# A change to a kernel

A Trainium2 kernel in raw Bass for eight cores. Each change is traced through the code before it is run; then its result is given, and at the end why.

## The inputs

From the reference program:

~~~python
kernel_name = 'mk_sandwich_d1_jaxref_4096_87aedc'
def setup_inputs(seed: int = 0):
    np.random.seed(seed)
    _w = jnp.asarray
    def _L0_attn_setup():
        import jax, jax.numpy as jnp
        import numpy as np
        BLOCK_H = 32
        BLOCK_W = 32
        N_FEAT = 4096
        K_FEAT = 4096
        key = jax.random.key(seed)
        k1, k2, k3 = jax.random.split(key, 3)
        data = jax.random.normal(k1, (4, 1024, K_FEAT), dtype=jnp.float32)
        weight = jax.random.normal(k2, (N_FEAT, K_FEAT), dtype=jnp.float32) * 0.02
        nb, kb = (N_FEAT // BLOCK_H, K_FEAT // BLOCK_W)
        block_pattern = jax.random.randint(k3, (nb, kb), 0, 2, dtype=jnp.int32)
        mask = jnp.repeat(jnp.repeat(block_pattern, BLOCK_H, axis=0), BLOCK_W, axis=1)
        return {'data': data, 'weight': weight, 'mask': mask}
    _L0_attn_in = _L0_attn_setup()
    def _L0_ffn_setup():
        import jax, jax.numpy as jnp
        import numpy as np
        N_EXPERTS = 28
        TOP_K = 2
        RANK = 8
        LORA_ALPHA = 16
        SCALING = LORA_ALPHA / RANK
        TEMP = 1.0
        key = jax.random.key(seed)
        ks = jax.random.split(key, 5)
        B, S, D_IN, D_OUT = (4, 2048, 4096, 4096)
        x = jax.random.normal(ks[0], (B, S, D_IN), dtype=jnp.float32)
        base_W = jax.random.normal(ks[1], (D_OUT, D_IN), dtype=jnp.float32) * (1.0 / np.sqrt(D_IN))
        gate_W = jax.random.normal(ks[2], (N_EXPERTS, D_IN), dtype=jnp.float32) * (1.0 / np.sqrt(D_IN))
        lora_A = jax.random.normal(ks[3], (N_EXPERTS, RANK, D_IN), dtype=jnp.float32) * (1.0 / np.sqrt(D_IN))
        lora_B = jax.random.normal(ks[4], (N_EXPERTS, D_OUT, RANK), dtype=jnp.float32) * 0.01
        return {'x': x, 'base_W': base_W, 'gate_W': gate_W, 'lora_A': lora_A, 'lora_B': lora_B}
    _L0_ffn_in = _L0_ffn_setup()
    _d = {
        "L0_attn_data": _L0_attn_in["data"],
        "L0_attn_weight": _L0_attn_in["weight"],
        "L0_attn_mask": _L0_attn_in["mask"],
        "L0_ffn_base_W": _L0_ffn_in["base_W"],
        "L0_ffn_gate_W": _L0_ffn_in["gate_W"],
        "L0_ffn_lora_A": _L0_ffn_in["lora_A"],
        "L0_ffn_lora_B": _L0_ffn_in["lora_B"],
    }
    _x0 = _d["L0_attn_data"]
    _d["L0_attn_data"] = jax.random.normal(jax.random.fold_in(jax.random.key(seed), 1), (1, 16384, 4096), dtype=_x0.dtype)
    del _x0
    return _d
~~~

## The kernel

This version passes the check below. Parts that the changes do not touch are left out, as marked.

~~~python
import numpy as np
import ml_dtypes
import concourse.bass as bass
import concourse.mybir as mybir
from concourse.bass_utils import run_bass_kernel_spmd
F32 = mybir.dt.float32
BF16 = mybir.dt.bfloat16
I32 = mybir.dt.int32
AF = mybir.ActivationFunctionType
ALU = mybir.AluOpType
AX = mybir.AxisListType
NEG_BIG = -1e30
EPS = 1e-5
RSQRT_SEED = 1597463007.0
D = 4096
T = 2048
NT = 16
KC = 32
SW = 512
NW = 256
NE = 28
R = 8
ER = NE * R
AGW = ER + NE
SCALING = 2.0
SLOT = 16 * SW
G0 = list(range(0, 8))
G1 = list(range(8, 16))
ALL = G0 + G1
BANKS = 8
NARROW = 4
C0W = NW + 2
class Job:
    def __init__(self, n0, nw, col, pieces, tiles, sub=4):
        self.n0 = n0
        self.nw = nw
        self.col = col
        self.pieces = pieces
        self.tiles = tiles
        self.subs = [tiles[i:i + sub] for i in range(0, len(tiles), sub)]
# ... lines 41 to 63 left out
JA, AG_ITEM, JB = jobs()
LAST_ITEM = JB[-2].pieces[1][0]
MISC_SLOT = 3
LAST_SLOT = 4
def places():
    last_misc = JA[8].pieces[0][0]
    slot_of = [MISC_SLOT, 0, 1, 2]
    for item in range(NARROW, LAST_ITEM):
        if item <= last_misc:
            slot_of.append([MISC_SLOT, 0, 1, 2][(item - NARROW) % 4])
        else:
            ages = {w: max(i for i in range(item) if slot_of[i] == w) for w in range(3)}
            slot_of.append(min(ages, key=ages.get))
    slot_of.append(LAST_SLOT)
    assert slot_of[last_misc] == MISC_SLOT
# ... lines 79 to 84 left out
PLACE, LAST_MISC = places()
PACE = {2: (7, 11), 3: (7, 15), 4: (6, 11), 5: (6, 15), 6: (5, 11), 7: (5, 15)}
NCA = 10
NCB = 8
FIRST = """k0 0.0 n0 1.0 n1 2.0 3.0 n2 0.1 4.0 n3 1.1 5.0 n4 2.1 6.0 n5 3.1 7.0 n6 4.1 8.0
# ... lines 90 to 93 left out
BEHIND = ({1: [0], 2: [1], 3: [2], 4: [3], 5: [4], 6: [5], 7: [6, 7]},
          {3: [8], 4: [9], 5: [10], 6: [11, 12], 7: [13], 8: [14], 9: [15]})
def steps():
# ... lines 97 to 110 left out
    for job in JA[9:]:
        for sub in job.subs[-2:]:
            yield "a", job, sub
            for t in BEHIND[0].get(n, []):
                yield "th", None, [t]
            n += 1
# ... lines 117 to 119 left out
    for job in JB[:8]:
        for sub in job.subs[:2]:
            if job is JB[0]:
                yield "tg", None, sub
            yield "b", job, sub
            for t in BEHIND[1].get(n, []):
                yield "th", None, [t]
            n += 1
# ... lines 128 to 141 left out
def narrow(job):
    return job.nw < SW
def direct(job):
    return job in JB[-2:]
# ... lines 146 to 156 left out
        for kind, job, tiles in steps():
            if kind == "cw":
                self.unit_free.append([("cv", 1)])
            elif kind == "mn":
                self.unit_free.append([("cd", tiles[0] + 1)])
            elif kind == "th":
                for _ in range(4):
                    ev += 1
                    self.unit_free.append([("ev", ev)])
                self.rows_done[kind, tiles[0]] = ev
            elif kind == "tg":
                ev += 1
                self.unit_free.append([("ev", ev)])
                for t in tiles:
                    self.rows_done[kind, t] = ev
            elif kind == "h":
                hu += 1
                self.unit_free.append([("hu", hu)])
                if tiles[0] in (G0[-1], G1[-1]):
                    self.item_free[AG_ITEM[job]] = ("hs", hu)
            else:
                for t in tiles:
                    ev += 1
                    m += 1
                    self.unit_free.append([("ev", ev)])
                    if job is JA[0]:
                        self.unit_free[-1].append(("xs", t + 1))
                    self.out_of[kind, job.n0, t] = ev
                    st += 1
                    if not direct(job):
                        self.store_of[kind, t] = st - 1
                    self.sub_done[kind, t] = ev
                    self.mm_of[kind, job.n0, t] = m
                if tiles[-1] == job.tiles[-1]:
                    if len(job.pieces) == 2:
                        first += 1
                        self.item_free[job.pieces[0][0]] = ("ra", first)
                    self.item_free[job.pieces[-1][0]] = ("mm", m)
                    self.jobs_out[kind, job.n0, tiles[-1]] = m
CNT = Count()
def units_of(what, of=None):
    out, n = {}, 0
    for kind, job, tiles in steps():
        if kind == what and (of is None or job is of):
            out[tiles[0]] = n
        n += (4 if kind == "th" else
              1 if kind in ("tg", "cw", "mn") else len(tiles))
    return out
MEAN_UNIT = units_of("mn")
CW_UNIT = units_of("cw")[0]
FIRST_UNIT = units_of("a", JA[0])
SQUARES = {121: [0, 1], 122: [2, 3], 123: [4], 124: [5], 125: [6, 7], 126: [8],
           127: [9], 128: [10, 11, 12, 13], 131: [14, 15], 132: [16, 17], 133:
           [18, 19], 135: [20], 136: [21], 137: [22], 138: [23], 139: [24],
           140: [25], 141: [26, 27], 142: [28], 143: [29], 157: [32], 158:
           [33], 159: [34], 160: [35], 161: [36], 162: [37], 163: [38], 164:
           [39], 165: [40], 166: [41], 167: [42], 168: [43], 169: [44], 170:
           [45], 171: [46], 172: [47], 173: [48], 174: [49], 175: [50], 176:
           [51], 177: [52], 178: [53], 179: [54], 180: [55], 181: [56], 182:
           [57], 183: [58], 184: [59], 185: [60], 186: [61], 187: [62], 188:
           [63]}
SQUARES_TH = {2: [30, 31]}
def host_layouts(W, mask, baseW, gateW, loraA, loraB):
    f = np.float32
    wp = W.reshape(8, SW, 128, 32).transpose(0, 2, 3, 1)
    wt0 = np.ones((128, KC, C0W), dtype=f)
    wt0[:, :, 0:NW] = wp[0][:, :, 0:NW]
    wtn = np.stack([wp[j // 2][:, :, j % 2 * NW:(j % 2 + 1) * NW]
                    for j in range(1, NARROW)])
    wtw = wp[2:].reshape(6, 128, 2, 16, SW).transpose(0, 2, 1, 3, 4)
    mk = mask.reshape(8, 16, 32, 128, 32).transpose(0, 3, 1, 2, 4)
    bw = baseW.reshape(8, SW, 2, 16, 128).transpose(0, 2, 4, 3, 1)
    agf = np.concatenate([loraA.reshape(ER, D).T, gateW.T], axis=1)
    ag = agf.reshape(KC, 128, AGW).transpose(1, 0, 2)
    lbf = np.zeros((256, D), dtype=f)
    lbf[:ER] = loraB.transpose(0, 2, 1).reshape(ER, D)
    lb = lbf.reshape(2, 128, 8, SW).transpose(2, 1, 0, 3)
    idm = np.asarray(np.eye(128).astype(ml_dtypes.bfloat16))
    c = np.ascontiguousarray
    return dict(wt0=wt0.reshape(128, KC * C0W),
                wtn=c(wtn, dtype=f).reshape(NARROW - 1, 128, 32 * NW),
                wtw=c(wtw, dtype=f).reshape(6, 2, 128, 16 * SW),
                mk=c(mk, dtype=np.int32).reshape(8, 128, 16 * 1024),
                bw=c(bw, dtype=f).reshape(8, 2, 128, 16 * SW),
                ag=c(ag, dtype=f).reshape(128, KC * AGW),
                lb=c(lb, dtype=f).reshape(8, 128, 2 * SW),
                id=idm)
def build(nc, io):
    x_ap, xp_ap, y_ap = io["x"], io["xp"], io["y"]
    wt0, wtn, wtw, mk, bw = io["wt0"], io["wtn"], io["wtw"], io["mk"], io["bw"]
    ag, lb, id_ap = io["ag"], io["lb"], io["id"]
    stg = {"a": nc.dram_tensor("stga", [NT, 128, D], BF16).ap(),
           "b": nc.dram_tensor("stgb", [NT, 128, D], BF16).ap()}
    x1s = nc.dram_tensor("x1s", [NT, 128, D], BF16).ap()
    from contextlib import ExitStack
    st_ = ExitStack()
    sb = lambda name, shape, dt: st_.enter_context(nc.sbuf_tensor(name, shape, dt))
    sem = lambda name: st_.enter_context(nc.semaphore(name))
    pair = lambda n: [sem(n + "0"), sem(n + "1")]
    xT = sb("xT", [128, NT * D], BF16)
    ring = sb("ring", [128, 3 * SLOT], BF16)
    misc = sb("misc", [128, 12288], BF16)
    evs = sb("evs", [128, 2 * 1024], BF16)
    reg = sb("reg", [128, 4096], BF16)
    ident = sb("ident", [128, 128], BF16)
    ones = sb("ones", [128, 128], BF16)
    diag = misc[:, 12032:12288]
    junk = sb("junk", [128, 1024], BF16)
    acol = sb("acol", [128, NT * NCA], F32)
    qcol = sb("qcol", [128, NT * NCA], F32)
    bm = sb("bm", [128, 128], F32)
    msum = sb("msum", [128, 128], F32)
    bst = sb("bst", [128, 48], F32)
    sst = sb("sst", [128, 640], F32)
    ps = [st_.enter_context(nc.psum_tensor(f"ps{i}", [128, 512], F32))
          for i in range(BANKS)]
    off = {}
    cur = 0
    for name, n in (("mv", 4), ("v1", 4), ("hv", 4), ("t4", 4), ("xs", NT),
                    ("nm0", NT), ("xv", 4 * NT), ("vy", 4), ("rr", 4), ("asum", 4), ("qsum", 4), ("mu", 4),
                    ("mrA", NT), ("fr", 1), ("rB", NT),
                    ("mrB", NT), ("lg", 4 * NE), ("m8", 32), ("i1", 8),
                    ("i2", 8), ("z1", NE), ("z2", NE), ("k1", 4 * NE),
                    ("k2", 4 * NE)):
        off[name] = cur
        cur += n
    assert cur <= 640
    gx = sb("gx", [128, 36], F32)
    goff = {"d": 0, "e": 4, "o": 8, "p1": 12, "p2": 16, "t": 20, "c1": 24,
            "c2": 28, "t3": 32}
    def S(name, i=0, n=1):
        return sst[:, off[name] + i:off[name] + i + n]
    def G(name, i=0, n=1):
        return gx[:, goff[name] + i:goff[name] + i + n]
    def slot(t):
        return xT[:, t * D:(t + 1) * D]
    def lhsT(t, k):
        return xT[:, t * D + k * 128:t * D + (k + 1) * 128]
    def slot3(t):
        return slot(t).rearrange("p (k z) -> p k z", k=KC, z=128)
    def wslot(item, n=SLOT):
        where = PLACE[item][0]
        if item == 0:
            return misc[:, 0:KC * C0W]
        if where == LAST_SLOT:
            return xT[:, 6 * D:8 * D]
        if where == MISC_SLOT:
            return misc[:, 0:n]
        return ring[:, where * SLOT:where * SLOT + n]
    def quarters():
        used, last, out = [0] * 6, {}, []
        for n in range(4 * NT):
            b = n % 6 if n < 32 else (n - 32) % 5
            out.append((b, used[b], last.get(b)))
            used[b] += 1
            last[b] = n
        return out
    XR = quarters()
    hfb = misc[:, 10240:12288]
    def xr(n):
        b = XR[n][0]
        return misc[:, b * 2048:(b + 1) * 2048].bitcast(F32)
    def mpiece(q):
        if q < 8:
            return xT[:, 8 * D + q * 2048:8 * D + (q + 1) * 2048]
        return reg[:, (q % 2) * 2048:(q % 2 + 1) * 2048]
    wsum = reg[:, 0:1024].bitcast(F32)
    whi = reg[:, 1024:1280]
    wlo = reg[:, 1280:1536]
    cwb = reg[:, 2048:2560].bitcast(F32)
    def hbt(g):
        return reg[:, 0:2048] if g == 0 else misc[:, 0:2048]
    def lbt(j):
        return reg[:, 2048 + (j % 2) * 1024:2048 + (j % 2 + 1) * 1024]
    def fz(t):
        return slot(2 * (t % 3))
    def fx(t):
        return slot(2 * (t % 3) + 1)
    def out_buffers():
        used, out = [0] * 4, []
        for n in range(2 * NT):
            t, q = n // 2, n % 2
            b = q if t < 8 else 2 + t % 2 if q == 0 else t % 2
            out.append((b, used[b]))
            used[b] += 1
        return out
    OUT = out_buffers()
    def fo(n):
        b = OUT[n][0]
        z = misc[:, 2048 + 4096 * b:2048 + 4096 * (b + 1)] if b < 2 else slot(n // 2)
        return z.bitcast(F32)
    s_w = [sem(f"s_w{i}") for i in range(5)]; s_wa = sem("s_wa")
    s_n = [sem(f"s_n{i}") for i in range(NARROW)]
    s_m = pair("s_m"); s_lb = pair("s_lb")
    s_x = [sem(f"s_x{i}") for i in range(NT)]
    s_me = [sem(f"s_me{i}") for i in range(8)]
    s_st = [sem(f"s_st{i}") for i in range(4)]; s_id = sem("s_id")
    s_y = [sem(f"s_y{i}") for i in range(2)]
    s_xr = [sem(f"s_xr{i}") for i in range(6)]
    s_x1w = pair("s_x1w"); c_tg = sem("c_tg")
    s_z = [sem(f"s_z{i}") for i in range(3)]
    s_fx = [sem(f"s_fx{i}") for i in range(3)]
    s_out = [sem(f"s_out{i}") for i in range(4)]
    c_fr = sem("c_fr"); c_fa = sem("c_fa")
    c_tp = sem("c_tp"); c_mm = sem("c_mm"); c_hs = sem("c_hs")
    c_ra = sem("c_ra"); c_ev = sem("c_ev"); c_hu = sem("c_hu")
    c_on = sem("c_on"); c_xs = sem("c_xs"); c_dg = sem("c_dg"); c_mn = sem("c_mn")
    c_cd = sem("c_cd"); c_ws = sem("c_ws"); c_cw = sem("c_cw"); c_cv = sem("c_cv")
    c_nm = sem("c_nm"); c_xv = sem("c_xv"); c_mr = sem("c_mr")
    c_ma = sem("c_ma")
    c_wm = sem("c_wm"); c_v = sem("c_v"); c_x1 = sem("c_x1")
    c_h = sem("c_h"); c_d = sem("c_d")
    c_e = sem("c_e"); c_y = sem("c_y")
    free_sem = {"cv": c_cv, "cd": c_cd, "xs": c_xs, "ev": c_ev, "hu": c_hu, "hs": c_hs, "ra": c_ra, "mm": c_mm}
    def wait_bank(eng, u):
        if u >= BANKS:
            for what, n in CNT.unit_free[u - BANKS]:
                eng.wait_ge(free_sem[what], n)
    def wait_store(eng, d):
        for e in range(max(d - 3, 0), d + 1):
            eng.wait_ge(s_st[e % 4], 16 * (e // 4 + 1))
    def wait_use(eng, pr, n):
        eng.wait_ge(pr[n % 2], 16 * (n // 2 + 1))
    NPIECE = 64
    def wait_mask(eng, q):
        if 4 <= q < 12:
            eng.wait_ge(c_ma, 2 * (q - 3))
        else:
            eng.wait_ge(c_mr, q + 1 if q < 4 else q - 7)
    with nc.Block() as block:
        @block.gpsimd
        def _(g):
            def mask_of(q0, n):
                for q in range(q0, q0 + n):
                    if q in (8, 9):
                        g.wait_ge(c_wm, 1)
                    if q >= 10:
                        wait_mask(g, q - 2)
                    g.dma_start(mpiece(q), mk[q // 8][:, (q % 8) * 2048:
                                                      (q % 8 + 1) * 2048]
                                ).then_inc(s_me[q] if q < 8 else s_m[q % 2], 16)
            def token_rows(t):
                if 8 <= t < 12:
                    wait_mask(g, 2 * (t - 8) + 1)
                for h in range(2):
                    z = slice(2048 * h, 2048 * (h + 1))
                    g.dma_start(slot(t)[:, z], xp_ap[t * 128:(t + 1) * 128, z]
                                ).then_inc(s_x[t], 16)
            def columns(c):
                g.dma_start(wslot(c), wtn[c - 1]).then_inc(s_n[c], 16)
            def weights(item, dst, src):
                where, before, _ = PLACE[item]
                if item == LAST_ITEM:
                    g.wait_ge(c_mm, CNT.mm_of["b", JB[7].n0, G0[-1]])
                elif before is not None:
                    what, n = CNT.item_free[before]
                    g.wait_ge(free_sem[what], n)
                g.dma_start(dst, src).then_inc(s_w[where], 16)
            def a_piece(job, h):
                item = job.pieces[h][0]
                weights(item, wslot(item), wtw[job.n0 // SW - 2][h])
            def low_rank(j):
                if j >= 2:
                    before = JB[j - 2]
                    g.wait_ge(c_mm, CNT.jobs_out["b", before.n0,
                                                 before.tiles[-1]])
                else:
                    wait_mask(g, NPIECE - 1)
                g.dma_start(lbt(j), lb[JB[j].n0 // SW]).then_inc(s_lb[j % 2], 16)
            def b_piece(j, h):
                item = JB[j].pieces[h][0]
                weights(item, wslot(item), bw[JB[j].n0 // SW][h])
            def b_job(j):
                low_rank(j)
                b_piece(j, 0)
                b_piece(j, 1)
            def first_half(h):
                z = slice(16 * h * C0W, 16 * (h + 1) * C0W)
                g.dma_start(wslot(0)[:, z], wt0[:, z]).then_inc(s_n[0] if h else s_wa, 16)
            mask_of(0, 4)
            first_half(0)
            first_half(1)
            token_rows(0)
            token_rows(1)
            mask_of(4, 4)
            columns(1)
            for t in range(2, NT - 2):
                token_rows(t)
            mask_of(8, 2)
            token_rows(NT - 2)
            token_rows(NT - 1)
            mask_of(10, 2)
            columns(2)
            mask_of(12, 4)
            columns(3)
            mask_of(16, 8)
            a_piece(JA[4], 0)
            a_piece(JA[4], 1)
            mask_of(24, 8)
            a_piece(JA[5], 0)
            made = 32
            for j in range(5, len(JA)):
                if made < NPIECE:
                    mask_of(made, 8)
                    made += 8
                a_piece(JA[j], 1)
                if j + 1 < len(JA):
                    a_piece(JA[j + 1], 0)
            weights(AG_ITEM[0], wslot(AG_ITEM[0], KC * AGW), ag)
            for j in range(7):
                b_job(j)
            weights(AG_ITEM[1], wslot(AG_ITEM[1], KC * AGW), ag)
            n = len(JB)
            for j in range(7, n - 2):
                b_job(j)
            b_piece(n - 2, 1)
            low_rank(n - 2)
            b_piece(n - 2, 0)
            b_piece(n - 1, 0)
            low_rank(n - 1)
            b_piece(n - 1, 1)
        @block.sync
        def _(sy):
            sy.dma_start(ident[:], id_ap).then_inc(s_id, 16)
            def load_y(t):
                wait_store(sy, CNT.store_of["a", t])
                sy.dma_start(slot(t), stg["a"][t]).then_inc(s_y[t % 2], 16)
            def load_xr(t, c):
                n = t * 4 + c
                if n == 0:
                    what, m = CNT.item_free[LAST_MISC]
                    sy.wait_ge(free_sem[what], m)
                b, _, last = XR[n]
                if last is not None:
                    sy.wait_ge(c_x1, last + 1)
                sy.dma_start(xr(n), x_ap[t * 128:(t + 1) * 128,
                                         c * 1024:(c + 1) * 1024]
                             ).then_inc(s_xr[b], 16)
            def between(tiles, nbuf):
                end = 4 * (tiles[-1] + 1)
                def load_rows(n0, n1):
                    for n in range(n0, min(n1, end)):
                        load_xr(n // 4, n % 4)
                n = 4 * tiles[0] + nbuf
                load_rows(4 * tiles[0], n)
                load_y(tiles[0])
                load_y(tiles[1])
                for t in tiles:
                    load_rows(n, n + 3)
                    if t + 2 in tiles:
                        load_y(t + 2)
                    sy.wait_ge(c_x1, 4 * (t + 1))
                    sy.dma_start(x1s[t], slot(t)).then_inc(s_x1w[t % 2], 16)
                    load_rows(n + 3, n + 4)
                    n += 4
            between(G0, 6)
            between(G1, 5)
            def load_final(t):
                if t >= 3:
                    sy.wait_ge(c_y, 2 * (t - 2))
                if t in PACE:
                    sy.wait_ge(c_mm, CNT.mm_of["b", PACE[t][0] * SW, PACE[t][1]])
                if t == 0:
                    wait_store(sy, CNT.store_of["b", G0[-1]])
                c = 0 if t < 8 else 2 * SW
                sy.dma_start(fx(t), x1s[t]).then_inc(s_fx[t % 3], 16)
                wait_store(sy, CNT.store_of["b", t])
                sy.dma_start(fz(t)[:, c:], stg["b"][t][:, c:]
                             ).then_inc(s_z[t % 3], 16)
            for t in range(3):
                load_final(t)
            for t in range(NT):
                for q in range(2):
                    n = 2 * t + q
                    sy.wait_ge(c_y, n + 1)
                    sy.dma_start(y_ap[t * 128:(t + 1) * 128,
                                      q * 2048:(q + 1) * 2048],
                                 fo(n)).then_inc(s_out[OUT[n][0]], 16)
                if t + 3 < NT:
                    load_final(t + 3)
            for n in range(2 * NT - 4, 2 * NT):
                b, uses = OUT[n]
                sy.wait_ge(s_out[b], 16 * (uses + 1))
        @block.tensor
        def _(pe):
            u = 0
            hs = 0
            seen = set()
            def bank(n):
                return ps[n % BANKS]
            def piece_ready(kind, item):
                if item in seen:
                    return
                seen.add(item)
                if kind == "a":
                    pe.wait_ge(c_wm, item + 1)
                else:
                    where, _, uses = PLACE[item]
                    pe.wait_ge(s_w[where], 16 * (uses + 1))
            def token_ready(kind, t):
                if (kind, t) in seen:
                    return
                seen.add((kind, t))
                if kind == "a0":
                    pe.wait_ge(s_x[t], 32)
                elif kind == "a":
                    pe.wait_ge(c_cd, t + 1)
                else:
                    pe.wait_ge(c_ev, CNT.rows_done["th", t])
            def turn_gated(n, tiles):
                pe.wait_ge(c_hu, tiles[-1] + 1)
                wait_bank(pe, n)
                for i, t in enumerate(tiles):
                    z8 = (t % 8) * 256
                    for c in range(2):
                        z = (c * 4 + i) * 128
                        ins = pe.transpose(
                            bank(n)[:].bitcast(BF16)[:, z:z + 128],
                            hfb[:, z8 + c * 128:z8 + (c + 1) * 128],
                            ident[:])
                ins.then_inc(c_tg, 1)
# ... lines 578 to 632 left out
                        piece_ready(kind, item)
                        w = wslot(item)
                        if last and gated:
                            turn_gated(*gated)
                            gated = None
                        for i, t in enumerate(tiles):
                            b = bank(u + i)
                            if h == 0:
                                token_ready("a0" if job is JA[0] else kind, t)
                                wait_bank(pe, u + i)
                            for k in range(k0, k1):
                                ins = pe.matmul(
                                    b[:, 0:ow], lhsT(t, k),
                                    w[:, (k - k0) * sw:(k - k0) * sw + ow],
                                    start=(k == 0),
                                    stop=(k == KC - 1 and not low))
                            if last and low:
                                wait_use(pe, s_lb, j)
                                if ("g", t) not in seen:
                                    seen.add(("g", t))
                                    pe.wait_ge(c_ev, CNT.rows_done["tg", t])
                                for c in range(2):
                                    z = c * 1024 + (t % 8) * 128
                                    ins = pe.matmul(
                                        b[:, 0:nw], hbt(t // 8)[:, z:z + 128],
                                        lbt(j)[:, c * SW:(c + 1) * SW],
                                        start=False, stop=(c == 1))
                            if last:
                                ins.then_inc(c_mm, 1)
                            elif tiles[-1] == job.tiles[-1] and t == tiles[-1]:
                                ins.then_inc(c_ra, 1)
                    u += len(tiles)
        @block.scalar
        def _(sc):
            u = 0
            tp = 0
            m = 0
            ev = 0
            def mask_sums(q):
                if q < 8:
                    sc.wait_ge(s_me[q], 16)
                else:
                    sc.wait_ge(s_m[q % 2], 16 * (q // 2 - 3))
                for b in range(2):
                    n = 2 * (q - 4) + b
                    if n:
                        sc.wait_ge(c_ma, n)
                    sc.activation(junk[:], mpiece(q)[:, 1024 * b:1024 * (b + 1)],
                                  AF.Copy, accum_out=msum[:, 2 * q + b:2 * q + b + 1]
                                  ).then_inc(c_ma, 1)
            def squares(n):
                b, uses, _ = XR[n]
                if n == 0:
                    sc.wait_ge(c_ma, 16)
                    sc.wait_ge(c_nm, 1)
                else:
                    sc.wait_ge(c_xv, n)
                sc.wait_ge(s_xr[b], 16 * (uses + 1))
                sc.activation(junk[:], xr(n), AF.Square, bias=S("nm0", n // 4),
                              accum_out=S("xv", n)).then_inc(c_xv, 1)
            def final(t):
                sc.wait_ge(c_fr, t - 7)
                sc.wait_ge(s_z[t % 3], 16 * (t // 3 + 1))
                sc.wait_ge(c_ev, CNT.sub_done["b", t])
                for q in range(2):
                    n = 2 * t + q
                    b, uses = OUT[n]
                    if uses:
                        sc.wait_ge(s_out[b], 16 * uses)
                    sc.activation(fo(n), fz(t)[:, 2048 * q:2048 * (q + 1)],
                                  AF.Identity, bias=S("mrB", t),
                                  scale=S("rB", t)).then_inc(c_fa, 1)
            tg = 0
            d = 0
            mask_sums(4)
            mask_sums(5)
            after = {1: [6, 7], CNT.mm_of["a", 0, 14]: [8], CNT.mm_of["a", 0, 15]: [9],
                     CNT.mm_of["a", NW, 13]: [10], CNT.mm_of["a", NW, 15]: [11]}
            for kind, job, tiles in steps():
                if kind == "tg":
                    tg += 1
                    sc.wait_ge(c_tg, tg)
                    z = (tiles[0] % 8) * 128
                    sc.activation(
                        hbt(tiles[0] // 8).rearrange("p (k z) -> p k z", k=2,
                                                     z=1024)[:, :, z:z + 512],
                        ps[u % BANKS][:].bitcast(BF16).rearrange(
                            "p (k z) -> p k z", k=2, z=512),
                        AF.Copy).then_inc(c_ev, 1)
                    ev += 1
                    u += 1
                elif kind in ("cw", "mn"):
                    u += 1
                elif kind == "th":
                    t = tiles[0]
                    for q in range(4):
                        tp += 1
                        sc.wait_ge(c_tp, tp)
                        sc.activation(slot(t)[:, q * 1024:(q + 1) * 1024],
                                      ps[u % BANKS][:].bitcast(BF16), AF.Copy
                                      ).then_inc(c_ev, 1)
                        ev += 1
                        u += 1
                    for n in SQUARES_TH.get(t, []):
                        squares(n)
                elif kind == "h":
                    t = tiles[0]
                    if t % 4 == 3:
                        sc.wait_ge(c_d, t // 4 + 1)
                        sc.activation(G("e", 0, 4), G("d", 0, 4), AF.Exp
                                      ).then_inc(c_e, 1)
                    u += 1
                else:
                    for t in tiles:
                        col = t * NCA + job.col
                        m += 1
                        sc.wait_ge(c_mm, m)
                        p = ps[u % BANKS][:, 0:job.nw]
                        if direct(job):
                            sc.wait_ge(c_y, 2 * (t - 2))
                            out = fz(t)[:, job.n0:job.n0 + job.nw]
                        else:
                            if d >= 4:
                                sc.wait_ge(s_st[d % 4], 16 * (d // 4))
                            e0 = (d % 4) * SW
                            out = evs[:, e0:e0 + job.nw]
                        sc.activation(out, p, AF.Copy,
                                      accum_out=acol[:, col:col + 1])
                        sc.activation(p, p, AF.Square,
                                      accum_out=qcol[:, col:col + 1]
                                      ).then_inc(c_ev, 1)
                        ev += 1
                        u += 1
                        if direct(job):
                            if job is JB[-2] and t > G1[1]:
                                final(t - 1)
                            if job is JB[-1] and t == G1[1]:
                                final(t - 1)
                            if job is JB[-1] and t == G1[-1]:
                                final(t)
                            continue
                        src = evs[:, e0:e0 + job.nw]
                        dst = stg[kind][t][:, job.n0:job.n0 + job.nw]
                        sc.wait_ge(c_ev, ev)
                        sc.dma_start(dst, src).then_inc(s_st[d % 4], 16)
                        d += 1
                        for q in after.get(m, []):
                            mask_sums(q)
                        for n in SQUARES.get(m, []):
                            squares(n)
        @block.vector
        def _(v):
            nv = {"n": 0}
            def vf(ins):
                ins.then_inc(c_v, 1)
                nv["n"] += 1
            def vw():
                v.wait_ge(c_v, nv["n"])
            def rsqrt(out, n):
                vw()
                vf(v.tensor_scalar(S("hv", 0, n), S("v1", 0, n), -0.5, None,
                                   ALU.mult))
                vf(v.tensor_scalar(out.bitcast(I32), S("v1", 0, n).bitcast(I32),
                                   -0.5, RSQRT_SEED, ALU.mult, ALU.add))
                for _ in range(3):
                    vw()
                    vf(v.tensor_tensor(S("t4", 0, n), out, out, ALU.mult))
                    vw()
                    vf(v.tensor_tensor(S("t4", 0, n), S("t4", 0, n),
                                       S("hv", 0, n), ALU.mult))
                    vw()
                    vf(v.scalar_tensor_tensor(out, S("t4", 0, n), 1.5, out,
                                              ALU.add, ALU.mult))
            def mask_of(q0, n):
                for q in range(q0, q0 + n):
                    if q < 8:
                        v.wait_ge(s_me[q], 16)
                    else:
                        v.wait_ge(s_m[q % 2], 16 * (q // 2 - 3))
                    v.tensor_reduce(msum[:, 2 * q:2 * q + 2],
                                    mpiece(q).rearrange("p (b z) -> p b z",
                                                        b=2, z=1024),
                                    AX.X, ALU.add).then_inc(c_mr, 1)
                mask_set(q0, n)
            def mask_set(q0, n):
                wait_mask(v, q0 + n - 1)
                vf(v.tensor_scalar(bm[:, 2 * q0:2 * (q0 + n)],
                                   msum[:, 2 * q0:2 * (q0 + n)], 0.0, None,
                                   ALU.is_gt))
            def masked(job, h):
                item, k0, k1 = job.pieces[h]
                w3 = wslot(item).rearrange("p (k n) -> p k n", k=k1 - k0,
                                           n=job.nw)
                where, _, uses = PLACE[item]
                vw()
                if narrow(job):
                    v.wait_ge(s_n[item], 16)
                else:
                    v.wait_ge(s_w[where], 16 * (uses + 1))
                for b in range(job.nw // 32):
                    c = job.n0 // 32 + b
# ... lines 834 to 838 left out
            def column_sums(h):
                s3 = wsum.rearrange("p (a n) -> p a n", a=2, n=NW)
                v.wait_ge(s_n[0] if h else s_wa, 16)
                for k in range(16 * h, 16 * h + 16, 2):
                    w2 = first[:, k:k + 2, 0:NW]
                    if k == 0:
                        continue
                    vw()
                    vf(v.tensor_tensor(s3, first[:, 0:2, 0:NW] if k == 2 else s3,
                                       w2, ALU.add))
# ... lines 849 to 865 left out
            def first_columns():
                for b in range(8):
                    w3 = first[:, :, b * 32:(b + 1) * 32]
                    ins = v.scalar_tensor_tensor(
                        w3, w3, bm[:, b:b + 1],
                        cwb[:, b * 32:(b + 1) * 32].unsqueeze(1).to_broadcast(
                            [128, KC, 32]), ALU.mult, ALU.add)
                ins.then_inc(c_wm, 1)
# ... lines 874 to 894 left out
                def cols(a):
                    return a[:, t0 * NCA:(t0 + n) * NCA].rearrange(
                        "p (t c) -> p t c", t=n, c=NCA)[:, :, 0:nc_]
                vf(v.tensor_reduce(S("asum", 0, n), cols(acol), AX.X, ALU.add))
                vf(v.tensor_reduce(S("qsum", 0, n), cols(qcol), AX.X, ALU.add))
                vw()
                vf(v.tensor_scalar(S("mu", 0, n), S("asum", 0, n), 1.0 / D,
                                   None, ALU.mult))
                vw()
                vf(v.tensor_tensor(S("t4", 0, n), S("mu", 0, n),
                                   S("mu", 0, n), ALU.mult))
                vw()
                vf(v.scalar_tensor_tensor(S("v1", 0, n), S("qsum", 0, n),
                                          1.0 / D, S("t4", 0, n), ALU.mult,
                                          ALU.subtract))
                vw()
                if kind == "a":
                    vf(v.tensor_scalar(S("vy", 0, n), S("v1", 0, n), 0.0, None,
                                       ALU.max))
                    vw()
                    return n
                vf(v.tensor_scalar(S("v1", 0, n), S("v1", 0, n), 0.0, EPS,
                                   ALU.max, ALU.add))
                rsqrt(S(rname, t0, n), n)
                vw()
                vf(v.scalar_tensor_tensor(S(mname, t0, n), S("mu", 0, n), -1.0,
                                          S(rname, t0, n), ALU.mult, ALU.mult))
                vw()
                return n
            def between(t):
                first_of = t in (G0[0], G1[0])
                rr = 2 * (t % 2)
                if t % 4 == 0:
                    out_stats("a", list(range(t, t + 4)), NCA, None, None)
                v.wait_ge(c_xv, 4 * (t + 1))
                vf(v.tensor_reduce(S("t4"), S("xv", 4 * t, 4), AX.X, ALU.add))
                if not first_of:
                    vf(v.tensor_scalar(S("v1", 1), S("mv", 2 * ((t - 1) % 2) + 1),
                                       EPS, None, ALU.add))
                vw()
                vf(v.tensor_scalar(S("t4"), S("t4"), EPS / D, EPS * EPS, ALU.mult,
                                   ALU.add))
                vw()
                vf(v.tensor_tensor(S("v1"), S("vy", t % 4), S("t4"), ALU.add))
                rsqrt(S("rr", rr, 1 if first_of else 2), 1 if first_of else 2)
                vw()
                vf(v.scalar_tensor_tensor(S("mrA", t), S("mu", t % 4), -1.0,
                                          S("rr", rr), ALU.mult, ALU.mult))
                vw()
                wait_use(v, s_y, t)
                y = slot(t)
                for c in range(4):
                    n = 4 * t + c
                    vf(v.tensor_scalar(xr(n), xr(n), S("mrA", t), None,
                                       ALU.add))
                    vw()
                    yc = y[:, 1024 * c:1024 * (c + 1)]
                    v.scalar_tensor_tensor(yc, yc, S("rr", rr), xr(n), ALU.mult,
                                           ALU.add).then_inc(c_x1, 1)
                    v.wait_ge(c_x1, n + 1)
                    for e in range(2):
                        vf(v.bn_stats(bst[:, 12 * c + 6 * e:12 * c + 6 * e + 6],
                                      yc[:, 512 * e:512 * (e + 1)]))
                vw()
                vf(v.bn_aggr(S("mv", 2 * (t % 2), 2), bst[:]))
                vw()
                if t in (G0[-1], G1[-1]):
                    vf(v.tensor_scalar(S("v1"), S("mv", 2 * (t % 2) + 1), EPS, None,
                                       ALU.add))
                    rsqrt(S("rr", 2 * ((t + 1) % 2) + 1), 1)
                    vw()
            def rows(t):
                wait_use(v, s_x1w, t)
                v.tensor_scalar(slot(t), slot(t), S("mv", 2 * (t % 2)),
                                S("rr", 2 * ((t + 1) % 2) + 1), ALU.subtract,
                                ALU.mult).then_inc(c_h, 1)
            hu = units_of("h")
            def gates(tiles):
                for i, t in enumerate(tiles):
                    p = ps[hu[t] % BANKS]
                    lg = S("lg", i * NE, NE)
                    v.wait_ge(c_hs, t + 1)
                    vf(v.tensor_copy(lg, p[:, ER:AGW]))
                    vw()
                    vf(v.max(out=S("m8", 8 * i, 8), in_=lg))
                    vw()
                    vf(v.tensor_copy(S("i1"), S("m8", 8 * i)))
                    vf(v.tensor_copy(S("i2", 0, 2), S("m8", 8 * i, 2)))
                    vw()
                    vf(v.match_replace(out=S("z1", 0, NE),
                                       in_to_replace=S("i1", 0, 8),
                                       in_values=lg, imm_value=NEG_BIG))
                    vf(v.match_replace(out=S("z2", 0, NE),
                                       in_to_replace=S("i2", 0, 8),
                                       in_values=lg, imm_value=NEG_BIG))
                    vw()
                    vf(v.tensor_tensor(S("k1", i * NE, NE), S("z1", 0, NE), lg,
                                       ALU.not_equal))
                    vf(v.tensor_tensor(S("k2", i * NE, NE), S("z2", 0, NE), lg,
                                       ALU.not_equal))
                vw()
                m3 = S("m8", 0, 32).rearrange("p (t c) -> p t c", t=4, c=8)
                v.tensor_tensor(G("d", 0, 4).unsqueeze(2), m3[:, :, 1:2],
                                m3[:, :, 0:1], ALU.subtract).then_inc(c_d, 1)
                v.wait_ge(c_e, tiles[0] // 4 + 1)
# ... lines 1000 to 1035 left out
            def final(t):
                if t % 4 == 0:
                    out_stats("b", list(range(t, t + 4)), NCB, "rB", "mrB")
                v.wait_ge(s_fx[t % 3], 16 * (t // 3 + 1))
                for q in range(2):
                    n = 2 * t + q
                    b, uses = OUT[n]
                    if uses:
                        v.wait_ge(s_out[b], 16 * uses)
                    r = slice(2048 * q, 2048 * (q + 1))
                    vf(v.tensor_scalar(fo(n), fx(t)[:, r], S("mrB", t), None,
                                       ALU.add))
                    if q == 0:
                        v.wait_ge(s_z[t % 3], 16 * (t // 3 + 1))
                    vw()
                    v.scalar_tensor_tensor(fo(n), fz(t)[:, r], S("rB", t),
                                           fo(n), ALU.mult, ALU.add
                                           ).then_inc(c_y, 1)
            def last_stats(t):
                out_stats("b", [t], NCB, "rB", "mrB")
                v.tensor_copy(S("fr"), S("rB", t)).then_inc(c_fr, 1)
            def last(t):
                v.wait_ge(s_fx[t % 3], 16 * (t // 3 + 1))
                for q in range(2):
                    n = 2 * t + q
                    v.wait_ge(c_fa, n - 15)
                    v.tensor_tensor(fo(n), fo(n),
                                    fx(t)[:, 2048 * q:2048 * (q + 1)],
                                    ALU.add).then_inc(c_y, 1)
# ... lines 1065 to 1075 left out
            masked(JA[1], 0)
            for t in range(2, NT):
                centred(t)
            mask_set(8, 4)
            masked(JA[2], 0)
            mask_of(12, 4)
            masked(JA[3], 0)
            v.wait_ge(c_xs, NT)
            v.tensor_scalar(S("nm0", 0, NT), S("xs", 0, NT), -1.0 / D, None,
                            ALU.mult).then_inc(c_nm, 1)
            mask_of(16, 8)
            masked(JA[4], 0)
# ... lines 1088 to 1136 left out
def kernel(L0_attn_data, L0_attn_weight, L0_attn_mask, L0_ffn_base_W,
# ... lines 1138 to 1153 left out
    io["x"] = nc.dram_tensor("x", [T, D], F32, kind="ExternalInput").ap()
    io["xp"] = nc.dram_tensor("xp", [T, D], F32, kind="ExternalInput").ap()
    io["y"] = nc.dram_tensor("y", [T, D], F32, kind="ExternalOutput").ap()
    for nm, dt_ in (("wt0", F32), ("wtn", F32), ("wtw", F32), ("mk", I32), ("bw", F32),
                    ("ag", F32), ("lb", F32), ("id", BF16)):
        io[nm] = nc.dram_tensor(nm, list(host[nm].shape), dt_,
# ... lines 1160 to 1171 left out
~~~

## The check

Each version is built for the chip and then run in the instruction-level simulator with its race detector on. The run must end, and the outputs must be finite and agree with the reference within bounds. A version can fail by a data race, a semaphore race, a deadlock, NaN or inf, wrong values, a read of memory that it has not written, or a refusal by the build. The simulator fills memory that was never written with NaN and refuses most reads of bytes that still belong to an earlier tile.

## Change 1, to the kernel above

~~~diff
--- before.py
+++ after.py
@@ -205,17 +205,7 @@
 MEAN_UNIT = units_of("mn")
 CW_UNIT = units_of("cw")[0]
 FIRST_UNIT = units_of("a", JA[0])
-SQUARES = {121: [0, 1], 122: [2, 3], 123: [4], 124: [5], 125: [6, 7], 126: [8],
-           127: [9], 128: [10, 11, 12, 13], 131: [14, 15], 132: [16, 17], 133:
-           [18, 19], 135: [20], 136: [21], 137: [22], 138: [23], 139: [24],
-           140: [25], 141: [26, 27], 142: [28], 143: [29], 157: [32], 158:
-           [33], 159: [34], 160: [35], 161: [36], 162: [37], 163: [38], 164:
-           [39], 165: [40], 166: [41], 167: [42], 168: [43], 169: [44], 170:
-           [45], 171: [46], 172: [47], 173: [48], 174: [49], 175: [50], 176:
-           [51], 177: [52], 178: [53], 179: [54], 180: [55], 181: [56], 182:
-           [57], 183: [58], 184: [59], 185: [60], 186: [61], 187: [62], 188:
-           [63]}
-SQUARES_TH = {2: [30, 31]}
+SQUARES = {58 + n: n for n in range(4 * NT)}
 def host_layouts(W, mask, baseW, gateW, loraA, loraB):
     f = np.float32
     wp = W.reshape(8, SW, 128, 32).transpose(0, 2, 3, 1)
@@ -316,6 +306,8 @@
     def xr(n):
         b = XR[n][0]
         return misc[:, b * 2048:(b + 1) * 2048].bitcast(F32)
+    def vx(n):
+        return misc[:, SLOT + (n % 2) * 2048:SLOT + (n % 2 + 1) * 2048].bitcast(F32)
     def mpiece(q):
         if q < 8:
             return xT[:, 8 * D + q * 2048:8 * D + (q + 1) * 2048]
@@ -353,6 +345,7 @@
     s_st = [sem(f"s_st{i}") for i in range(4)]; s_id = sem("s_id")
     s_y = [sem(f"s_y{i}") for i in range(2)]
     s_xr = [sem(f"s_xr{i}") for i in range(6)]
+    s_vx = pair("s_vx")
     s_x1w = pair("s_x1w"); c_tg = sem("c_tg")
     s_z = [sem(f"s_z{i}") for i in range(3)]
     s_fx = [sem(f"s_fx{i}") for i in range(3)]
@@ -486,6 +479,7 @@
                 if n == 0:
                     what, m = CNT.item_free[LAST_MISC]
                     sy.wait_ge(free_sem[what], m)
+                    sy.wait_ge(c_xv, 4 * NT)
                 b, _, last = XR[n]
                 if last is not None:
                     sy.wait_ge(c_x1, last + 1)
@@ -509,6 +503,14 @@
                     sy.dma_start(x1s[t], slot(t)).then_inc(s_x1w[t % 2], 16)
                     load_rows(n + 3, n + 4)
                     n += 4
+            sy.wait_ge(c_nm, 1)
+            for n in range(4 * NT):
+                t, c = n // 4, n % 4
+                if n >= 2:
+                    sy.wait_ge(c_xv, n - 1)
+                sy.dma_start(vx(n), x_ap[t * 128:(t + 1) * 128,
+                                         c * 1024:(c + 1) * 1024]
+                             ).then_inc(s_vx[n % 2], 16)
             between(G0, 6)
             between(G1, 5)
             def load_final(t):
@@ -681,14 +683,13 @@
                                   AF.Copy, accum_out=msum[:, 2 * q + b:2 * q + b + 1]
                                   ).then_inc(c_ma, 1)
             def squares(n):
-                b, uses, _ = XR[n]
                 if n == 0:
                     sc.wait_ge(c_ma, 16)
                     sc.wait_ge(c_nm, 1)
                 else:
                     sc.wait_ge(c_xv, n)
-                sc.wait_ge(s_xr[b], 16 * (uses + 1))
-                sc.activation(junk[:], xr(n), AF.Square, bias=S("nm0", n // 4),
+                wait_use(sc, s_vx, n)
+                sc.activation(junk[:], vx(n), AF.Square, bias=S("nm0", n // 4),
                               accum_out=S("xv", n)).then_inc(c_xv, 1)
             def final(t):
                 sc.wait_ge(c_fr, t - 7)
@@ -733,8 +734,6 @@
                                       ).then_inc(c_ev, 1)
                         ev += 1
                         u += 1
-                    for n in SQUARES_TH.get(t, []):
-                        squares(n)
                 elif kind == "h":
                     t = tiles[0]
                     if t % 4 == 3:
@@ -778,8 +777,8 @@
                         d += 1
                         for q in after.get(m, []):
                             mask_sums(q)
-                        for n in SQUARES.get(m, []):
-                            squares(n)
+                        if m in SQUARES:
+                            squares(SQUARES[m])
         @block.vector
         def _(v):
             nv = {"n": 0}
@@ -945,6 +944,8 @@
                 y = slot(t)
                 for c in range(4):
                     n = 4 * t + c
+                    b, uses, _ = XR[n]
+                    v.wait_ge(s_xr[b], 16 * (uses + 1))
                     vf(v.tensor_scalar(xr(n), xr(n), S("mrA", t), None,
                                        ALU.add))
                     vw()
~~~

### Trace

1. The hunks in order.
- `SQUARES` becomes `{58 + n: n ...}`, one square per `m` from 58 to 121. `SQUARES_TH` goes.
- `vx(n)` is new: `misc` columns 8192–10239 for even n, 10240–12287 for odd n, viewed as F32.
- `s_vx` is a new semaphore pair.
- `load_xr` at n = 0 also waits `c_xv >= 64`.
- The sync queue gets 64 loads into `vx` before `between(G0, 6)`.
- `squares` waits on `s_vx` and reads `vx(n)` instead of `xr(n)`.
- The `SQUARES_TH` loop in the scalar "th" branch goes, and the lookup after `mask_sums` becomes a single call.
- Vector `between` waits `s_xr[b]` before each `xr(n)`.

2. The schedule: does every square get issued, exactly once? `NCA = 10` jobs of 16 tiles give "a" units m = 1..160. Key 58 calls square 0, 90 calls 32, and 121 calls 63. The lookup sits after the `direct(job)` `continue`, but direct jobs are the last two of `JB`, beyond 160. `m` rises by one per unit, so 64 calls occur in order. The removed `SQUARES_TH` held only squares 30 and 31, now under 88 and 89.

3. Bounds and neighbours of `vx`. `misc` has 12288 columns; `vx(1)` ends at 8192 + 4096 = 12288. A 2048-column bf16 slice becomes 1024 F32 columns, equal to the DRAM piece and to `junk`. Wide weights in the misc slot end at 8192 (`misc[:, 0:n]`). The `ag` item is 32 × 252 = 8064 columns, also below. Three other printed views overlap: `wslot(0)` with 32 × 258 = 8256 columns reaches 64 columns into `vx(0)`; `diag` at 12032–12287 and `hfb` at 10240–12287 lie in `vx(1)`. `xr(4)` and `xr(5)` cover the same bytes as the two buffers.

4. Can load 0 overwrite the tail of item 0 while the first job uses it? On the sync queue `sy.wait_ge(c_nm, 1)` stands before load 0. `c_nm` comes from the vector operation behind `v.wait_ge(c_xs, NT)`. `CNT` lists `("xs", t + 1)` as a release of the bank of tile t of `JA[0]`, so 16 means that all sixteen first-job outputs have been consumed after accumulation. The ones column at 256 of `wt0` supplies these sums. Matmuls finish in program order, as the Trainium skill states in its TensorE page, so reads of item 0 are over. The first columns were masked before those matmuls (`c_wm`). The overlap is ordered by this chain.

5. Can load 1 overwrite `diag`? Its users are in `centred` on vector and in the tensor section's `mn` matmuls, which are left out. Printed lines show `mn` units released by `c_cd`, and `centred(t)` for t = 2..15 issued on vector before `v.wait_ge(c_xs, NT)` and the `c_nm` operation. A `mn` bank is consumed by the centring step, so a vector that has gone past `centred(15)` should already have waited for its matmul. That rests partly on unseen lines, but nothing printed reads `diag` later. `hfb` is read by `turn_gated`, after gates for rows made by `between`; `between` needs `c_xv`, so its writes come after the squares of that tile. For the whole region the sync wait `c_xv >= 64` precedes the first `xr` load, which every `between(0)` needs, so all 64 squares precede `hfb`.

6. Recycling of the two buffers. n = 0 and 1 load at once. n = 2 waits `c_xv >= 1`, square 0 done. n = 32 waits 31, square 30 done, the last reader of the even buffer. n = 63 waits 62, square 61 done. `squares(n)` waits `s_vx[n % 2] >= 16 * (n // 2 + 1)`: 16 for 0 and 1, 272 for 32, 512 for 63. Could a later load on the same semaphore fill the count? Load n + 2 is issued only after square n, which had waited for the full count. One load per semaphore is in flight, as the DMA page of the Trainium skill demands.

7. Is there a cycle around m = 58? The first two jobs give at most 32 units, so m = 58 includes units of `JA[2]` or later. Those matmuls need `masked(JA[2], 0)`, which vector issues after every `centred(t)`. What remains before `c_nm` is `mask_of(12, 4)`, `masked(JA[3], 0)` and the `c_xs` wait. Mask pieces 12–15 wait only for sums of earlier pieces; `columns(3)` fills its own ring slot with no previous occupant.

8. Does square 0's `c_ma >= 16` close at m = 58? The `after` table triggers pieces 8–11 at units of the first two jobs. `mask_set(8, 4)` waits for piece 11 (`c_ma` 16) before `masked(JA[2], 0)`. Hence the sums were issued before any `JA[2]` unit could exist, and scalar at m = 58 has passed them. Vector therefore reaches `c_nm` with scalar stopped at m = 58, and load 0 starts.

9. Do the sync queue's new waits block something that squares need? While in the new loop it waits only on `c_nm` and on squares already loaded. After square 63 at m = 121 it meets the misc release and `c_xv >= 64`. `x1s` stores and `load_y` come later and feed no unit at or before m = 121: centring uses `xp` from the gpsimd queue. The last "a" item is also fed by gpsimd. No cycle forms.

10. Vector lost the implied wait on the `xr` load, since squares no longer read it. The added `v.wait_ge(s_xr[b], 16 * (uses + 1))` restores it. For n = 0 it is 16 on buffer 0; n = 6 reuses buffer 0 with 32. For n = 32, `XR` returns to buffer 0 after the first group's uses 0, 6, 12, 18, 24 and 30, so uses = 6 and the wait is 112. Refill waits `c_x1 >= last + 1`, incremented by the operation that reads `xr(last)`, after its `s_xr` wait. The in-place add follows the load, so no stale or missing rows are used.

11. The first `xr(4)` and `xr(5)` loads against the last squares: both follow n = 0 on the sync sequencer, which has waited `c_xv >= 64`. The completion of square 63 orders reads of `vx(0)` and `vx(1)` before those writes. Later misc users, `fo` and `hbt(1)`, follow vector's consumption of `xr`.

12. Scalar side operands: `nm0` is covered by `c_nm`; `junk` is ordered by `c_ma >= 16` for square 0 and `c_xv >= n` afterwards. `xv` is read by vector after `c_xv >= 4 * (t + 1)`. The load is F32 to F32 on an HWDGE queue with no cast, and `x_ap` has the same rows and columns as the former `xr` source, so the statistic is unchanged. Two more semaphores leave the printed list below the 256 on the core, of which some are reserved.

13. Forecast: the change should pass. The riskiest access is the write of `vx(1)` over `diag`, closed as far as printed lines go by the vector order ending in `c_nm`, with the unseen body of `centred` as the residual risk. The next is `vx(0)` over the tail of item 0, closed by `v.wait_ge(c_xs, NT)`.

Verdict before the run: it passes the check (chance of passing: 88 in 100).

### Result

The version passed the check. It also gave the right result on a Trainium2 chip.

## Why change 1 passed

A near version failed with a data race:

~~~text
RaceCondition: Single-core race (core 0)
READ(misc) without proper synchronization with prior op WRITE(misc) that updates s_xr0 to 32, but this READ only waited on s_xr0 >= 16. The prior op is SDMA packets on HWDGE queue of SP (qSPDynamicHW) engines 0,1,2,3,4,5,6,7,8,9,10,11,12,13,14,15 (#73 on engine 0).
Prior Instruction I-486 :  SP DMACopy out=[dt.float32@misc_set:[[6144, 128], [1, 1024]]] in=[dt.float32@x_set+526336:[[4096, 128], [1, 1024]]] queue=qSPDynamicHW mode=Copy oob_is_err=True cce_op=AluOpType.bypass single_packet=False ant_dge_precooked=True  update:S[s_xr0]+=16
[cut]
~~~

From that version to this one:

~~~diff
--- before.py
+++ after.py
@@ -945,4 +945,6 @@
                 for c in range(4):
                     n = 4 * t + c
+                    b, uses, _ = XR[n]
+                    v.wait_ge(s_xr[b], 16 * (uses + 1))
                     vf(v.tensor_scalar(xr(n), xr(n), S("mrA", t), None,
                                        ALU.add))
~~~

The change takes away the wait that covered vector's read of `xr(n)`. Before it, `squares(n)` waited `s_xr` and raised `c_xv`, and vector's `between` waited `c_xv` up to `4 * (t + 1)`, so each load had landed before vector used it. Now `squares` waits `s_vx` and reads `vx(n)`, and `c_xv` says nothing about `xr`. The added `v.wait_ge(s_xr[b], 16 * (uses + 1))` restores that order.

The near version lacked just those two lines. Its message names a write of `misc` that takes `s_xr0` to 32. Source offset 526336 is 128 * 4096 + 2048, so t = 1, c = 2: n = 6, the second use of buffer 0. The message, as cut, does not name the reader, but the two added lines guard vector's use of `xr(n)` and nothing else differs, so it is vector's read of `xr(6)`. Loads 0 to 5 precede `load_y(0)` on sync, and load 6 follows `load_y(1)`, so vector's `wait_use(v, s_y, t)` likely covers the former only. That agrees with the Trainium skill's DMA page, where a semaphore increment lands after every earlier write of its SDMA engine. In this version n = 6 waits for 32. The rule, wait for a DMA's own full count, comes from that page and the message.

The new `vx` loads hold too: `c_xv >= n - 1` before refill, `c_xv >= 64` before the first `xr` load.

The trace in hindsight. The forecast was right, and step 10 decided it: it saw that vector "lost the implied wait" and that the new line gives 16, 32 and 112 for n = 0, 6 and 32, which recount correctly. Step 3 is false in "Three other printed views overlap": besides `wslot(0)`, `diag`, `hfb` and the `xr` views, `fo` in buffer 1 covers columns 6144 to 10239 and so meets `vx(0)`. Step 11 covers it with the later `misc` users. Step 2's "`NCA = 10` jobs of 16 tiles" is not supported: `jobs()` is left out, and the keys up to 7 in `BEHIND[0]`, beside `job.subs[-2:]` over `JA[9:]`, point to more jobs, some of fewer tiles. Its total of 160 still holds, as each of the 16 tiles has ten columns in `acol`. Step 5 on `diag` rested on left-out lines of `centred`, as it said. Step 7 took the `c_xs` wait to clear, and the lines that raise `c_xs` are left out. The pass settles both doubts for this version, and the chip run gave the right result.

To carry over. When a reader is moved to another buffer, list every engine that relied on its wait, and check that each remaining reader of the old buffer waits for that load's own full count, itself or through another engine that has waited for it, second use of the buffer included.
